# A change to a kernel

A Trainium2 kernel in Tile for eight cores. Each change is traced through the code before it is run; then its result is given, and at the end why.

## The inputs

From the reference program:

~~~python
kernel_name = 'mk_adaln_d1_jaxref_r8_6a9619'
_drawn_inputs = setup_float32
def setup_float32(seed: int=0):
    np.random.seed(seed)
    _w = jnp.asarray
    def _L0_attn_setup():
        import jax, jax.numpy as jnp
        import numpy as np
        EPS = 1.1920929e-07
        def _rms(x):
            return x * jax.lax.rsqrt(jnp.mean(x * x, axis=-1, keepdims=True) + EPS)
        key = jax.random.key(0)
        k0, k1, k2, k3 = jax.random.split(key, 4)
        B, S, D, DFF = (4, 256, 256, 1024)
        x = jax.random.normal(k0, (B, S, D), dtype=jnp.float32)
        w_qkv = jax.random.normal(k1, (3 * D, D), dtype=jnp.float32) * 0.02
        w_swiglu = jax.random.normal(k2, (2 * DFF, D), dtype=jnp.float32) * 0.02
        w_out = jax.random.normal(k3, (D, DFF), dtype=jnp.float32) * 0.02
        return {'x': x, 'w_qkv': w_qkv, 'w_swiglu': w_swiglu, 'w_out': w_out}
    _L0_attn_in = _L0_attn_setup()
    def _L0_ffn_setup():
        import jax, jax.numpy as jnp
        import numpy as np
        DIM_IN = 256
        DIM_HIDDEN = 1024
        key = jax.random.key(0)
        k_x, k_g, k_u, k_d = jax.random.split(key, 4)
        s_in = 1.0 / np.sqrt(DIM_IN)
        s_hid = 1.0 / np.sqrt(DIM_HIDDEN)
        x = jax.random.normal(k_x, (4, 256, DIM_IN), dtype=jnp.float32)
        w_gate = jax.random.uniform(k_g, (DIM_HIDDEN, DIM_IN), jnp.float32, -s_in, s_in)
        w_up = jax.random.uniform(k_u, (DIM_HIDDEN, DIM_IN), jnp.float32, -s_in, s_in)
        w_down = jax.random.uniform(k_d, (DIM_IN, DIM_HIDDEN), jnp.float32, -s_hid, s_hid)
        return {'x': x, 'w_gate': w_gate, 'w_up': w_up, 'w_down': w_down}
    _L0_ffn_in = _L0_ffn_setup()
    _L0_c = _w((lambda *s: np.random.randn(*s).astype(np.float32) * 0.05)(16, 256))
    _L0_wmod = _w((lambda *s: np.random.randn(*s).astype(np.float32) * 0.05)(256, 6 * 256) * 256 ** (-0.5))
    _d = {'L0_attn_x': _L0_attn_in['x'], 'L0_attn_w_qkv': _L0_attn_in['w_qkv'], 'L0_attn_w_swiglu': _L0_attn_in['w_swiglu'], 'L0_attn_w_out': _L0_attn_in['w_out'], 'L0_ffn_w_gate': _L0_ffn_in['w_gate'], 'L0_ffn_w_up': _L0_ffn_in['w_up'], 'L0_ffn_w_down': _L0_ffn_in['w_down'], 'L0_c': _L0_c, 'L0_wmod': _L0_wmod}
    _x0 = _d['L0_attn_x']
    _d['L0_attn_x'] = jax.random.normal(jax.random.fold_in(jax.random.key(0), 1), (16, 256, 256), dtype=_x0.dtype)
    del _x0
    return _d
def setup_float32(seed=0):
    import zlib
    import numpy as np
    out = dict(_drawn_inputs(seed))
    spreads = {}
    factors = {'L0_attn_w_qkv': 8.0,
     'L0_attn_w_swiglu': 8.0,
     'L0_attn_w_out': 8.0,
     'L0_ffn_w_gate': 5.331,
     'L0_ffn_w_up': 5.071,
     'L0_ffn_w_down': 5.069}
    for name, (base, spread) in spreads.items():
        noise = np.random.default_rng([zlib.crc32(name.encode()), seed]).standard_normal(out[name].shape)
        drawn = base * np.exp(spread * noise) if base else spread * noise
        out[name] = jnp.asarray(drawn.astype(out[name].dtype))
    for name, factor in factors.items():
        out[name] = (out[name] * factor).astype(out[name].dtype)
    return out
def setup_inputs():
    return {k: jnp.asarray(v).astype(jnp.bfloat16) for k, v in setup_float32(0).items()}
~~~

## The kernel

This version passes the check below.

~~~python
from contextlib import ExitStack
from concourse import mybir
import concourse.bass as bass
from concourse.libnrt import (
    PhysicalAddress,
    get_dma_mask_from_physical,
    logical_to_physical_core_id,
)
BF = mybir.dt.bfloat16
F32 = mybir.dt.float32
AF = mybir.ActivationFunctionType
OP = mybir.AluOpType
EPS_RMS = 1.1920929e-07
EPS_LN = 1e-05
GROUPS = [list(range(8))]
def input_shard_spec():
    ax = ("core_a", "core_b", "hbm")
    return {"L0_attn_x": (ax, None, None), "L0_c": (ax, None)}
def _send_to_root(arm):
    rank = arm.logical % 8
    root = logical_to_physical_core_id(
        arm.logical - rank, arm.node_id_4, trn_type="TRN2"
    )
    pa = PhysicalAddress.from_phys(root, node_id=arm.node_id_4)
    return pa, get_dma_mask_from_physical(arm.pa.phys, root)
def _arrivals_at_root(arm):
    root = arm.pa.phys
    total = 0
    for r in range(1, 8):
        src = logical_to_physical_core_id(
            arm.logical + r, arm.node_id_4, trn_type="TRN2"
        )
        total += bin(get_dma_mask_from_physical(src, root)).count("1")
    return total
def kernel(tc, ins, outs):
    nc = tc.nc
    x_d, c_d = ins["L0_attn_x"], ins["L0_c"]
    wqkv_d, wsw_d, wo_d = ins["L0_attn_w_qkv"], ins["L0_attn_w_swiglu"], ins["L0_attn_w_out"]
    wg_d, wu_d, wd_d = ins["L0_ffn_w_gate"], ins["L0_ffn_w_up"], ins["L0_ffn_w_down"]
    wmod_d = ins["L0_wmod"]
    out = outs[0]
    with ExitStack() as st:
        cst = st.enter_context(tc.sbuf_pool(name="cst", bufs=1))
        wk = st.enter_context(tc.sbuf_pool(name="wk", bufs=2))
        wk3 = st.enter_context(tc.sbuf_pool(name="wk3", bufs=3))
        ps = st.enter_context(tc.psum_pool(name="ps", bufs=7))
        ps1 = st.enter_context(tc.psum_pool(name="ps1", bufs=1))
        def bank(shape, dt=F32):
            return ps.tile(shape, dt, name="bank", tag="bank")
        def flat(t):
            return t.rearrange("p a b -> p (a b)")
        sched = st.enter_context(ExitStack())
        sched.enter_context(tc.manual_schedule())
        x_sb = [cst.tile([128, 2, 256], BF, name=f"x_sb{b}") for b in range(2)]
        wmod = cst.tile([128, 2, 1536], BF, name="wmod")
        c_sb = cst.tile([128, 2, 2], BF, name="c_sb")
        wm_v = wmod_d.rearrange("(p k) n -> p k n", p=128)
        def load_x(eng, b):
            eng.dma_start(out=x_sb[b][:], in_=x_d[b].rearrange("(t p) d -> p t d", p=128))
        def load_T(w_d, name):
            rows, cols = w_d.shape
            t = cst.tile([128, cols // 128, rows], BF, name=name)
            nc.sync.dma_start_transpose(out=t[:], in_=w_d[:, :])
            return t
        load_x(nc.sync, 0)
        nc.scalar.dma_start(out=c_sb[:], in_=c_d.rearrange("b (p k) -> p b k", p=128))
        nc.sync.dma_start(out=wmod[:, :, 0:512], in_=wm_v[:, :, 0:512])
        load_x(nc.scalar, 1)
        nc.scalar.preload_act_table_set("natural_log_exp_and_others")
        wqkvT = load_T(wqkv_d, "wqkvT")
        nc.scalar.dma_start(out=wmod[:, :, 512:1536], in_=wm_v[:, :, 512:1536])
        wswT = load_T(wsw_d, "wswT")
        woT = load_T(wo_d, "woT")
        wgT = load_T(wg_d, "wgT")
        wuT = load_T(wu_d, "wuT")
        wdT = load_T(wd_d, "wdT")
        ones = cst.tile([128, 512], BF, name="ones")
        nc.vector.memset(ones[:], 1.0)
        one = cst.tile([128, 1], F32, name="one")
        nc.vector.memset(one[:], 1.0)
        eps_ln = cst.tile([128, 1], F32, name="eps_ln")
        nc.vector.memset(eps_ln[:], EPS_LN)
        mhalf = cst.tile([128, 2], F32, name="mhalf")
        nc.vector.memset(mhalf[:], -0.5)
        ident = cst.tile([128, 128], BF, name="ident")
        nc.gpsimd.affine_select(
            out=ident[:], in_=ones[:, 0:128], pattern=[[1, 128]], compare_op=OP.is_equal,
            fill=0.0, base=0, channel_multiplier=-1,
        )
        tri = cst.tile([128, 256], BF, name="tri")
        nc.gpsimd.affine_select(
            out=tri[:], in_=ones[:, 0:256], pattern=[[1, 256]], compare_op=OP.is_ge,
            fill=0.0, base=0, channel_multiplier=-1,
        )
        small = ps1.tile([128, 512], F32, name="small")
        pm = small[:, 0:16].rearrange("p (f b) -> p f b", b=2)
        pss = small[:, 16:20].rearrange("p (b t) -> p b t", t=2)
        pwarm = small[:, 128:512]
        pgm = small[:, 32:40].rearrange("p (f b) -> p f b", b=2)
        def warm(n, wb):
            for _ in range(n):
                nc.tensor.matmul(
                    flat(wb)[:, 0:384], lhsT=ones[:, 0:128], rhs=ones[:, 0:384],
                    start=True, stop=True,
                )
        ec = cst.tile([128, 2, 2], F32, name="ec")
        sc = cst.tile([128, 2, 2], BF, name="sc")
        sc_lo = cst.tile([128, 2, 2], BF, name="sc_lo")
        gm = cst.tile([128, 4, 2], F32, name="gm")
        dg = cst.tile([128, 2, 2, 2, 128], BF, name="dg")
        mod = cst.tile([128, 8, 2], F32, name="mod")
        def silu_c1():
            nc.scalar.activation(ec[:], c_sb[:], AF.Exp, scale=-1.0)
        def silu_c2():
            nc.scalar.activation(ec[:], ec[:], AF.Ln, bias=one[:])
        def silu_c3():
            nc.scalar.activation(ec[:], ec[:], AF.Exp, scale=-1.0)
        def silu_c4():
            nc.vector.tensor_tensor(sc[:], ec[:], c_sb[:], OP.mult)
        def silu_c_lo():
            nc.gpsimd.tensor_tensor(ec[:], ec[:], c_sb[:], OP.mult)
            nc.gpsimd.tensor_tensor(sc_lo[:], ec[:], sc[:], OP.subtract)
        def mod_cols_mm(base, col):
            for f in range(4):
                for k in range(2):
                    nc.tensor.matmul(
                        pm[:, base + f, :], lhsT=wmod[:, k, col + f * 128 : col + (f + 1) * 128],
                        rhs=sc[:, :, k], start=(k == 0), stop=(k == 1),
                    )
        def mod_cols_ev(base):
            nc.vector.tensor_copy(mod[:, base : base + 2, :], pm[:, base : base + 2, :])
            nc.vector.tensor_scalar(
                mod[:, base + 2 : base + 4, :], pm[:, base + 2 : base + 4, :], 1.0, None, OP.add
            )
        def gate_cols():
            for f in range(4):
                col = (512 if f < 2 else 1280) + (f % 2) * 128
                for k in range(4):
                    nc.tensor.matmul(
                        pgm[:, f, :], lhsT=wmod[:, k % 2, col : col + 128],
                        rhs=(sc, sc_lo)[k // 2][:, :, k % 2], start=(k == 0), stop=(k == 3),
                    )
        gs, na, sg = (cst.tile([128, 4, 2], F32, name=n) for n in ("gs", "gna", "gsg"))
        def gate_cols_ev():
            nc.vector.tensor_copy(gs[:], pgm)
        def gate_fn():
            nc.vector.scalar_tensor_tensor(na[:], gs[:], -1.0, gs[:], OP.mult, OP.max)
            nc.vector.tensor_scalar(sg[:], gs[:], 0.0, 0.5, OP.is_ge, OP.subtract)
            nc.vector.scalar_tensor_tensor(gm[:], na[:], 0.25, sg[:], OP.max, OP.mult)
        def gate_diag(i, eng):
            for b in range(2):
                for d in range(2):
                    eng.tensor_scalar(
                        dg[:, i, b, d, :], ident[:], gm[:, 2 * i + d, b : b + 1], 2.0,
                        OP.mult, OP.mult,
                    )
        def gate_rows(i, pg):
            nc.tensor.matmul(
                pg[:], lhsT=ones[:, 0:128], rhs=dg[:, i].rearrange("p b d q -> p (b d q)"),
                start=True, stop=True,
            )
        def gate_ev(pg, i):
            gt = cst.tile([128, 2, 256], BF, name=f"gate{i}")
            if i == 0:
                nc.vector.tensor_copy(flat(gt[:]), pg[:])
            else:
                nc.scalar.activation(flat(gt[:]), pg[:], AF.Copy)
            return gt
        def prescale(wT, gt, b, name):
            o = cst.tile([128, 8, 256], BF, name=name)
            for h in range(0, 8, 4):
                nc.gpsimd.tensor_tensor(
                    o[:, h : h + 4, :], wT[:, h : h + 4, :],
                    gt[:, b : b + 1, :].to_broadcast([128, 4, 256]), OP.mult,
                )
            return o
        def ln_stats(src, tag):
            mv = wk.tile([128, 2, 2], F32, name="mv" + tag)
            for t in range(2):
                s6 = wk.tile([128, 6], F32, name=f"s6{t}" + tag)
                nc.vector.bn_stats(s6[:], src[t])
                nc.vector.bn_aggr(mv[:, t, :], s6[:])
            return mv
        def ln_apply(src, mv, rstd, tag):
            xn = wk.tile([128, 2, 256], BF, name="xn" + tag)
            for t in range(2):
                nc.vector.tensor_scalar(
                    xn[:, t, :], src[t], mv[:, t, 0:1], rstd[:, t : t + 1],
                    OP.subtract, OP.mult,
                )
            return xn
        def tr_half(pt, src, t):
            for d in range(2):
                nc.tensor.transpose(
                    pt[:, d, t * 128 : (t + 1) * 128],
                    src[:, t, d * 128 : (d + 1) * 128], ident[:],
                )
        def tr(src, split):
            if split:
                pt = [bank([128, 256], BF), bank([128, 256], BF)]
            else:
                p = bank([128, 2, 256], BF)
                pt = [p[:, d, :] for d in range(2)]
            for t in range(2):
                for d in range(2):
                    nc.tensor.transpose(
                        pt[d][:, t * 128 : (t + 1) * 128],
                        src[:, t, d * 128 : (d + 1) * 128], ident[:],
                    )
            return pt
        def ev_act(hT, pt, d, base, b):
            nc.scalar.activation(
                hT[:, d, :], pt[d][:, :], AF.Identity,
                bias=mod[:, base + d, b : b + 1], scale=mod[:, base + 2 + d, b : b + 1],
            )
        def ev_dve(hT, pt, d, base, b):
            nc.vector.tensor_scalar(
                hT[:, d, :], pt[d][:, :], mod[:, base + 2 + d, b : b + 1],
                mod[:, base + d, b : b + 1], OP.mult, OP.add,
            )
        class F:
            pass
        fr = [F(), F()]
        def f_bn(b, t):
            f = fr[b]
            if t == 0:
                f.mv = wk.tile([128, 2, 2], F32, name="mva")
                f.s6 = [wk.tile([128, 6], F32, name=f"s6a{i}") for i in range(2)]
            nc.vector.bn_stats(f.s6[t][:], x_sb[b][:, t, :])
        def f_ag(b, t):
            f = fr[b]
            nc.vector.bn_aggr(f.mv[:, t, :], f.s6[t][:])
        def f_rstd_pool(b):
            f = fr[b]
            f.rstd = wk.tile([128, 2], F32, name="rstda")
            nc.gpsimd.tensor_scalar(f.rstd[:], f.mv[:, :, 1], EPS_LN, None, OP.add)
            nc.gpsimd.tensor_tensor(f.rstd[:], f.rstd[:], mhalf[:], OP.pow)
        def f_rstd(b):
            f = fr[b]
            f.rstd = wk.tile([128, 2], F32, name="rstda")
            nc.scalar.activation(f.rstd[:], f.mv[:, :, 1], AF.Ln, bias=eps_ln[:])
            nc.scalar.activation(f.rstd[:], f.rstd[:], AF.Exp, scale=-0.5)
        def f_rstd_t(b, t, step):
            f = fr[b]
            if t == 0 and step == 0:
                f.rstd = wk.tile([128, 2], F32, name="rstda")
            r = f.rstd[:, t : t + 1]
            if step == 0:
                nc.scalar.activation(r, f.mv[:, t, 1:2], AF.Ln, bias=eps_ln[:])
            else:
                nc.scalar.activation(r, r, AF.Exp, scale=-0.5)
        def f_norm_t(b, t):
            f = fr[b]
            if t == 0:
                f.xn = wk.tile([128, 2, 256], BF, name="xna")
                f.hT = cst.tile([128, 2, 256], BF, name=f"hT{b}")
            nc.vector.tensor_scalar(
                f.xn[:, t, :], x_sb[b][:, t, :], f.mv[:, t, 0:1], f.rstd[:, t : t + 1],
                OP.subtract, OP.mult,
            )
        def f_norm(b):
            f_norm_t(b, 0)
            f_norm_t(b, 1)
        def f_tr(b):
            fr[b].pt = tr(fr[b].xn, b == 0)
        def f_sq(b, eng):
            f = fr[b]
            f.sq = wk.tile([128, 2, 256], BF, name="sq")
            eng.tensor_tensor(f.sq[:], f.hT[:], f.hT[:], OP.mult)
        def f_qk(b, t):
            f = fr[b]
            pq = bank([128, 512])
            for d in range(2):
                nc.tensor.matmul(
                    pq[:], lhsT=f.hT[:, d, t * 128 : (t + 1) * 128], rhs=wqkvT[:, d, 0:512],
                    start=(d == 0), stop=(d == 1),
                )
            if t == 0:
                f.pq = [pq]
                f.nq = [None, None]
                f.ms = [wk.tile([128, 2], F32, name=f"ms{i}") for i in range(2)]
                f.rs = wk.tile([128, 2, 3], F32, name="rs")
                f.e, f.w, f.wv = (wk.tile([128, 2, 256], BF, name=n) for n in ("e", "w", "wv"))
            else:
                f.pq.append(pq)
        def f_ss(b):
            f = fr[b]
            for t in range(2):
                for d in range(2):
                    nc.tensor.matmul(
                        pss[:, b, t : t + 1], lhsT=f.sq[:, d, t * 128 : (t + 1) * 128],
                        rhs=ones[:, 0:1], start=(d == 0), stop=(d == 1),
                    )
        def f_ah(b):
            f = fr[b]
            f.ah = wk.tile([128, 2], F32, name="ah")
            f.eh = wk.tile([128, 2], F32, name="eh")
            nc.vector.tensor_scalar(f.ah[:], pss[:, b, :], 1.0 / 256, EPS_RMS, OP.mult, OP.add)
            nc.vector.tensor_scalar(
                f.eh[:], pss[:, b, :], EPS_RMS / 256, EPS_RMS * EPS_RMS, OP.mult, OP.add
            )
        def f_v(b):
            f = fr[b]
            f.pv = bank([128, 2, 256])
            for t in range(2):
                for d in range(2):
                    nc.tensor.matmul(
                        f.pv[:, t, :], lhsT=f.hT[:, d, t * 128 : (t + 1) * 128],
                        rhs=wqkvT[:, d, 512:768], start=(d == 0), stop=(d == 1),
                    )
        def f_ms_act(b, t, i):
            f = fr[b]
            junk = wk.tile([128, 256], BF, name="junk")
            nc.scalar.activation(
                junk[:], f.pq[t][:, i * 256 : (i + 1) * 256], AF.Square, scale=1.0 / 16,
                accum_out=f.ms[t][:, i : i + 1],
            )
        def f_ms_dve(b, t, ii, mid=()):
            mid = list(mid)
            f = fr[b]
            mv = wk.tile([128, 2, 2], F32, name="mvq")
            s6 = [wk.tile([128, 6], F32, name=f"s6q{i}") for i in range(2)]
            for i in ii:
                nc.vector.bn_stats(s6[i][:], f.pq[t][:, i * 256 : (i + 1) * 256])
                if mid:
                    mid.pop(0)()
            for i in ii:
                nc.vector.bn_aggr(mv[:, i, :], s6[i][:])
            for i in ii:
                nc.vector.scalar_tensor_tensor(
                    f.ms[t][:, i : i + 1], mv[:, i, 0:1], mv[:, i, 0:1], mv[:, i, 1:2],
                    OP.mult, OP.add,
                )
        def f_rh(b):
            f = fr[b]
            nc.scalar.activation(f.rs[:, :, 2], f.ah[:], AF.Ln)
        def f_r(b, t):
            f = fr[b]
            nc.scalar.activation(f.rs[:, t, 0:2], f.ms[t][:], AF.Ln, bias=f.eh[:, t : t + 1])
            nc.scalar.activation(f.rs[:, t, :], f.rs[:, t, :], AF.Exp, scale=-0.5)
            nq = wk.tile([128, 1], F32, name=f"nq{t}")
            nc.scalar.activation(nq[:], f.rs[:, t, 0:1], AF.Copy, scale=-1.0)
            f.nq[t] = nq
        def f_r2(b):
            f = fr[b]
            for t in range(2):
                nc.scalar.activation(
                    f.rs[:, t, 0:2], f.ms[t][:], AF.Ln, bias=f.eh[:, t : t + 1]
                )
            nc.scalar.activation(f.rs[:], f.rs[:], AF.Exp, scale=-0.5)
            nq = wk.tile([128, 2], F32, name="nqb")
            nc.scalar.activation(nq[:], f.rs[:, :, 0], AF.Copy, scale=-1.0)
            f.nq = [nq[:, t : t + 1] for t in range(2)]
        def f_w(b, t):
            f = fr[b]
            nc.scalar.activation(f.w[:, t, :], f.pq[t][:, 256:512], AF.Exp, scale=f.rs[:, t, 1:2])
        def f_e(b, t):
            f = fr[b]
            nc.scalar.activation(f.e[:, t, :], f.pq[t][:, 0:256], AF.Exp, scale=f.nq[t][:])
        def f_exp(b, t):
            f_w(b, t)
            f_e(b, t)
        def f_wv(b, t):
            f = fr[b]
            nc.vector.scalar_tensor_tensor(
                f.wv[:, t, :], f.pv[:, t, :], f.rs[:, t, 2:3], f.w[:, t, :], OP.mult, OP.mult
            )
        def f_et(b, t):
            f = fr[b]
            if t == 0:
                f.pe_ = bank([128, 2, 256], BF)
                f.e1 = wk.tile([128, 2, 256], BF, name="e1")
            tr_half(f.pe_, f.e, t)
        def f_e1(b):
            f = fr[b]
            nc.vector.tensor_scalar(flat(f.e1[:]), flat(f.pe_[:]), 1.0, None, OP.add)
        def f_cum_alloc(b):
            fr[b].pw, fr[b].pkv = bank([128, 2, 256]), bank([128, 2, 256])
        def f_cum(b):
            f = fr[b]
            for d in range(2):
                ds_ = slice(d * 128, (d + 1) * 128)
                for src, dst in ((f.w, f.pw), (f.wv, f.pkv)):
                    nc.tensor.matmul(
                        dst[:, d, :], lhsT=src[:, 0, ds_], rhs=tri[:], start=True, stop=False
                    )
                    nc.tensor.matmul(
                        dst[:, d, 128:256], lhsT=src[:, 1, ds_], rhs=tri[:, 0:128],
                        start=False, stop=True,
                    )
        def f_den(b):
            f = fr[b]
            f.den = wk.tile([128, 2, 256], F32, name="den")
            for d in range(2):
                nc.vector.scalar_tensor_tensor(
                    f.den[:, d, :], f.pw[:, d, :], 1e-06, f.e1[:, d, :], OP.add, OP.mult
                )
        def f_rec(b):
            f = fr[b]
            ld = wk.tile([128, 2, 256], F32, name="ld")
            f.rec = wk.tile([128, 2, 256], F32, name="rec")
            for d in range(2):
                nc.scalar.activation(ld[:, d, :], f.den[:, d, :], AF.Ln)
            for d in range(2):
                nc.scalar.activation(f.rec[:, d, :], ld[:, d, :], AF.Exp, scale=-1.0)
        def f_y(b, d):
            f = fr[b]
            if d == 0:
                f.yT = cst.tile([128, 2, 256], BF, name=f"yT{b}")
            nc.vector.tensor_tensor(f.yT[:, d, :], f.pkv[:, d, :], f.rec[:, d, :], OP.mult)
        def glu_mm(inT, uT, uoff, gT, goff, jp):
            pu, pg = bank([128, 2, 256]), bank([128, 2, 256])
            for dst, wT, off in ((pg, gT, goff), (pu, uT, uoff)):
                for jj in range(2):
                    j = jp * 2 + jj
                    for d in range(2):
                        nc.tensor.matmul(
                            dst[:, jj, :], lhsT=wT[:, d, off + j * 128 : off + (j + 1) * 128],
                            rhs=inT[:, d, :], start=(d == 0), stop=(d == 1),
                        )
            return pu, pg
        def glu_ev(a, pp, jp):
            pu, pg = pp
            sg = wk3.tile([128, 512], BF, name="sgl")
            nc.scalar.activation(sg[:], flat(pg[:]), AF.Silu)
            nc.vector.tensor_tensor(
                flat(a[:, jp * 2 : jp * 2 + 2, :]), flat(pu[:]), sg[:], OP.mult
            )
        a1 = [cst.tile([128, 8, 256], BF, name=f"a1{b}") for b in range(2)]
        a2 = [cst.tile([128, 8, 256], BF, name=f"a2{b}") for b in range(2)]
        def s5_mm(b, jp):
            return glu_mm(fr[b].yT, wswT, 0, wswT, 1024, jp)
        def s5(b, jp):
            glu_ev(a1[b], s5_mm(b, jp), jp)
        def glu_ev2(a, pp, jp):
            pu, pg = pp
            for jj in range(2):
                sg = wk3.tile([128, 256], BF, name="sgh")
                nc.scalar.activation(sg[:], pg[:, jj, :], AF.Silu)
                nc.vector.tensor_tensor(a[:, jp * 2 + jj, :], pu[:, jj, :], sg[:], OP.mult)
        def s8_mm(b, jp):
            return glu_mm(fr[b].h2, wuT, 0, wgT, 0, jp)
        def s8(b, jp):
            glu_ev(a2[b], s8_mm(b, jp), jp)
        def s6_mm(b, order):
            f = fr[b]
            f.po = [bank([128, 256]) for _ in range(2)]
            f.x1 = cst.tile([128, 2, 256], BF, name=f"x1{b}")
            for t, js in order:
                ts = slice(t * 128, (t + 1) * 128)
                po = f.po[t]
                if js[0] == 0:
                    nc.tensor.matmul(
                        po[:], lhsT=ident[:], rhs=x_sb[b][:, t, :], start=True, stop=False
                    )
                    for d in range(2):
                        nc.tensor.matmul(
                            po[:, d * 128 : (d + 1) * 128], lhsT=f.hT[:, d, ts],
                            rhs=dg[:, 0, b, d, :], start=False, stop=False,
                        )
                for j in js:
                    nc.tensor.matmul(
                        po[:], lhsT=a1[b][:, j, ts], rhs=f.wo[:, j, :], start=False, stop=(j == 7)
                    )
        def s6_ev(b, t):
            f = fr[b]
            nc.scalar.activation(f.x1[:, t, :], f.po[t][:], AF.Copy)
        def ln2_st(b, t):
            f = fr[b]
            if t == 0:
                f.mv2 = wk.tile([128, 2, 2], F32, name="mvb")
            s6_ = wk.tile([128, 6], F32, name=f"s6b{t}")
            nc.vector.bn_stats(s6_[:], f.x1[:, t, :])
            nc.vector.bn_aggr(f.mv2[:, t, :], s6_[:])
        def ln2_rstd(b):
            f = fr[b]
            ve = wk.tile([128, 2], F32, name="ve")
            nc.gpsimd.tensor_scalar(ve[:], f.mv2[:, :, 1], EPS_LN, None, OP.add)
            f.rstd2 = wk.tile([128, 2], F32, name="rstdb")
            nc.gpsimd.tensor_tensor(f.rstd2[:], ve[:], mhalf[:], OP.pow)
        def ln2_xn(b):
            f = fr[b]
            f.xn2 = ln_apply([f.x1[:, t, :] for t in range(2)], f.mv2, f.rstd2, "b")
        def t2_mm(b):
            fr[b].pt2 = tr(fr[b].xn2, True)
        def t2_ev(b):
            f = fr[b]
            pt = f.pt2
            f.h2 = cst.tile([128, 2, 256], BF, name=f"h2T{b}")
            ev_act(f.h2, pt, 0, 4, b)
            ev_dve(f.h2, pt, 1, 4, b)
        fin = [None] * 4
        ov = out.rearrange("(r b) (t p) d -> b t p r d", r=8, p=128)
        def s9(b, t):
            f = fr[b]
            po = bank([128, 256])
            for j in range(8):
                nc.tensor.matmul(
                    po[:], lhsT=a2[b][:, j, t * 128 : (t + 1) * 128], rhs=f.wd[:, j, :],
                    start=(j == 0), stop=(j == 7),
                )
            o = cst.tile([128, 256], BF, name=f"fin{b}{t}")
            nc.vector.tensor_tensor(o[:], po[:], f.x1[:, t, :], OP.add)
            fin[2 * b + t] = o
        wb = bank([128, 2, 256])
        warm(11, wb[:])
        f_bn(0, 0)
        f_ag(0, 0)
        f_bn(0, 1)
        f_ag(0, 1)
        silu_c1()
        f_rstd_t(0, 0, 0)
        silu_c2()
        f_rstd_t(0, 0, 1)
        silu_c3()
        f_rstd_t(0, 1, 0)
        f_rstd_t(0, 1, 1)
        f_norm_t(0, 0)
        silu_c4()
        f_norm_t(0, 1)
        f_bn(1, 0)
        mod_cols_mm(0, 0)
        f_tr(0)
        mod_cols_ev(0)
        silu_c_lo()
        warm(2, wb[:])
        ev_act(fr[0].hT, fr[0].pt, 0, 0, 0)
        ev_dve(fr[0].hT, fr[0].pt, 1, 0, 0)
        f_bn(1, 1)
        f_sq(0, nc.gpsimd)
        f_ag(1, 0)
        f_ag(1, 1)
        f_rstd(1)
        f_qk(0, 0)
        f_qk(0, 1)
        f_norm(1)
        f_ms_act(0, 0, 0)
        f_ms_act(0, 0, 1)
        f_ss(0)
        f_tr(1)
        f_v(0)
        f_ms_dve(0, 1, (0, 1), [lambda: f_ah(0)])
        f_rh(0)
        f_r(0, 0)
        f_exp(0, 0)
        ev_dve(fr[1].hT, fr[1].pt, 0, 0, 1)
        ev_dve(fr[1].hT, fr[1].pt, 1, 0, 1)
        f_sq(1, nc.gpsimd)
        f_r(0, 1)
        f_exp(0, 1)
        f_wv(0, 0)
        f_qk(1, 0)
        f_qk(1, 1)
        f_v(1)
        gate_cols()
        f_ms_dve(1, 0, (0, 1), [lambda: f_wv(0, 1)])
        f_et(0, 0)
        f_et(0, 1)
        f_cum_alloc(0)
        warm(1, fr[0].pw[:])
        f_cum(0)
        f_ms_act(1, 1, 0)
        f_ms_act(1, 1, 1)
        gate_cols_ev()
        gate_fn()
        gate_diag(0, nc.gpsimd)
        gate_diag(1, nc.gpsimd)
        f_ss(1)
        f_ah(1)
        f_rh(1)
        f_r2(1)
        f_w(1, 0)
        f_w(1, 1)
        f_e1(0)
        f_den(0)
        mod_cols_mm(4, 768)
        f_e(1, 0)
        f_e(1, 1)
        f_wv(1, 0)
        f_wv(1, 1)
        f_rec(0)
        f_et(1, 0)
        f_et(1, 1)
        f_cum_alloc(1)
        warm(2, fr[1].pw[:])
        f_cum(1)
        pga = bank([128, 512])
        warm(3, pga[:].rearrange("p (a b) -> p a b", a=2))
        f_y(0, 0)
        f_y(0, 1)
        f_e1(1)
        f_den(1)
        gate_rows(0, pga)
        mod_cols_ev(4)
        pp = [s5_mm(0, 0)]
        f_rec(1)
        gates = [gate_ev(pga, 0)]
        f_y(1, 0)
        f_y(1, 1)
        nc.scalar.preload_act_table_set("silu_and_others")
        fr[0].wo = prescale(woT, gates[0], 0, "wo0")
        fr[1].wo = prescale(woT, gates[0], 1, "wo1")
        recv = [cst.tile([128, 8, 256], BF, name=f"recv{k}") for k in range(4)]
        pp.append(s5_mm(0, 1))
        pgb = bank([128, 512])
        gate_rows(1, pgb)
        glu_ev(a1[0], pp[0], 0)
        glu_ev(a1[0], pp[1], 1)
        gates.append(gate_ev(pgb, 1))
        s5(0, 2)
        s5(0, 3)
        s5(1, 0)
        s6_mm(0, [(0, range(8)), (1, range(8))])
        s6_ev(0, 0)
        ln2_st(0, 0)
        pp = s5_mm(1, 1)
        s6_ev(0, 1)
        ln2_st(0, 1)
        ln2_rstd(0)
        glu_ev(a1[1], pp, 1)
        fr[0].wd = prescale(wdT, gates[1], 0, "wd0")
        for i, w in enumerate((wqkvT, wswT, woT, wgT, wuT, wdT)):
            nc.gpsimd.tensor_copy(recv[0][:, 0, i : i + 1], w[:, 0, 0:1])
        coll = st.enter_context(ExitStack())
        cc = coll.enter_context(
            tc.collective(replica_groups=GROUPS, shared_outs=[r[:] for r in recv], sems=4)
        )
        pp = s5_mm(1, 2)
        ln2_xn(0)
        glu_ev(a1[1], pp, 2)
        pp = s5_mm(1, 3)
        t2_mm(0)
        glu_ev(a1[1], pp, 3)
        t2_ev(0)
        sp = [(0, range(6)), (1, range(6)), (0, range(6, 8)), (1, range(6, 8))]
        s6_mm(1, sp)
        pp = s8_mm(0, 0)
        s6_ev(1, 0)
        ln2_st(1, 0)
        s6_ev(1, 1)
        ln2_st(1, 1)
        ln2_rstd(1)
        fr[1].wd = prescale(wdT, gates[1], 1, "wd1")
        glu_ev(a2[0], pp, 0)
        pp = s8_mm(0, 1)
        ln2_xn(1)
        glu_ev(a2[0], pp, 1)
        pp = s8_mm(0, 2)
        t2_mm(1)
        glu_ev(a2[0], pp, 2)
        t2_ev(1)
        s8(0, 3)
        s8(1, 0)
        s9(0, 0)
        s9(0, 1)
        s8(1, 1)
        s8(1, 2)
        glu_ev2(a2[1], s8_mm(1, 3), 3)
        s9(1, 0)
        s9(1, 1)
        sched.close()
        for arm in tc.SwitchCoreId([mybir.EngineType.Pool, mybir.EngineType.SP]):
            rank = arm.logical % 8
            if rank == 0:
                cc.wait_entry_barrier(synchronizes=[recv[0][:]])
                for k in range(4):
                    cc.wait_inc(cc.sems[k], _arrivals_at_root(arm), acquire=[recv[k][:]])
                def own(k):
                    nc.sync.dma_start(out=ov[k // 2, k % 2][:, 0, :], in_=fin[k][:])
                def others(k):
                    nc.sync.dma_start(
                        out=ov[k // 2, k % 2][:, 1:8, :], in_=recv[k][:, 1:8, :]
                    )
                own(0), others(0), own(1), others(1), own(2), own(3), others(2), others(3)
            else:
                pa, mask = _send_to_root(arm)
                for k in range(4):
                    cc.remote_dma(
                        recv[k][:, rank, :], fin[k][:], remote_sem=cc.sems[k],
                        pid=pa.pnc, routing_id=pa.rid, dma_engine_mask=mask,
                    )
        coll.close()
~~~

## The check

Each version is built for the chip and then run in the instruction-level simulator with its race detector on. The run must end, and the outputs must be finite and agree with the reference within bounds. A version can fail by a data race, a semaphore race, a deadlock, NaN or inf, wrong values, a read of memory that it has not written, or a refusal by the build. The simulator fills memory that was never written with NaN and refuses most reads of bytes that still belong to an earlier tile. Tile gives a tile its slot at its first write; tiles of one tag take their slots in the order in which the code first writes them, while other ready work may be reordered; a deadlock over slots is found when the kernel is built. The race detector takes semaphore waits and drains, with what follows from them, as order. Queue order serves between TensorE's matmuls and transposes, except in the row-tile case below; on another engine it does not order a compute instruction's write after an earlier compute instruction's read, whatever the distance. It also counts as data races, when nothing orders them, two engines on one PSUM bank and 32-partition quadrant, reads included; two matmuls from different row tiles of one tiling mode into one bank and quadrant; and two Pool instructions in which different Q7 cores both read or both write the same 16 partitions, the cores being counted from each operand's start partition. A wait on an engine's compute instruction covers its earlier compute instructions. Most reads of SBUF or PSUM bytes last written under another tensor's name are refused, padding included.

## Change 1, to the kernel above

~~~diff
--- before.py
+++ after.py
@@ -65,8 +65,8 @@
         load_x(nc.sync, 0)
         nc.scalar.dma_start(out=c_sb[:], in_=c_d.rearrange("b (p k) -> p b k", p=128))
         nc.sync.dma_start(out=wmod[:, :, 0:512], in_=wm_v[:, :, 0:512])
+        nc.scalar.preload_act_table_set("natural_log_exp_and_others")
         load_x(nc.scalar, 1)
-        nc.scalar.preload_act_table_set("natural_log_exp_and_others")
         wqkvT = load_T(wqkv_d, "wqkvT")
         nc.scalar.dma_start(out=wmod[:, :, 512:1536], in_=wm_v[:, :, 512:1536])
         wswT = load_T(wsw_d, "wswT")
@@ -144,9 +144,12 @@
         def gate_cols_ev():
             nc.vector.tensor_copy(gs[:], pgm)
         def gate_fn():
-            nc.vector.scalar_tensor_tensor(na[:], gs[:], -1.0, gs[:], OP.mult, OP.max)
-            nc.vector.tensor_scalar(sg[:], gs[:], 0.0, 0.5, OP.is_ge, OP.subtract)
-            nc.vector.scalar_tensor_tensor(gm[:], na[:], 0.25, sg[:], OP.max, OP.mult)
+            g = nc.gpsimd
+            g.tensor_scalar(na[:], gs[:], -1.0, None, OP.mult)
+            g.tensor_tensor(na[:], na[:], gs[:], OP.max)
+            g.tensor_scalar(sg[:], gs[:], 0.0, 0.5, OP.is_ge, OP.subtract)
+            g.tensor_scalar(na[:], na[:], 0.25, None, OP.max)
+            g.tensor_tensor(gm[:], na[:], sg[:], OP.mult)
         def gate_diag(i, eng):
             for b in range(2):
                 for d in range(2):
@@ -261,8 +264,14 @@
         def f_norm(b):
             f_norm_t(b, 0)
             f_norm_t(b, 1)
-        def f_tr(b):
-            fr[b].pt = tr(fr[b].xn, b == 0)
+        def f_tr_alloc(b):
+            fr[b].pt = [bank([128, 256], BF), bank([128, 256], BF)]
+        def f_tr_t(b, t):
+            for d in range(2):
+                nc.tensor.transpose(
+                    fr[b].pt[d][:, t * 128 : (t + 1) * 128],
+                    fr[b].xn[:, t, d * 128 : (d + 1) * 128], ident[:],
+                )
         def f_sq(b, eng):
             f = fr[b]
             f.sq = wk.tile([128, 2, 256], BF, name="sq")
@@ -334,19 +343,17 @@
         def f_rh(b):
             f = fr[b]
             nc.scalar.activation(f.rs[:, :, 2], f.ah[:], AF.Ln)
+        def f_rln(b, t):
+            f = fr[b]
+            nc.scalar.activation(f.rs[:, t, 0:2], f.ms[t][:], AF.Ln, bias=f.eh[:, t : t + 1])
         def f_r(b, t):
             f = fr[b]
-            nc.scalar.activation(f.rs[:, t, 0:2], f.ms[t][:], AF.Ln, bias=f.eh[:, t : t + 1])
             nc.scalar.activation(f.rs[:, t, :], f.rs[:, t, :], AF.Exp, scale=-0.5)
             nq = wk.tile([128, 1], F32, name=f"nq{t}")
             nc.scalar.activation(nq[:], f.rs[:, t, 0:1], AF.Copy, scale=-1.0)
             f.nq[t] = nq
         def f_r2(b):
             f = fr[b]
-            for t in range(2):
-                nc.scalar.activation(
-                    f.rs[:, t, 0:2], f.ms[t][:], AF.Ln, bias=f.eh[:, t : t + 1]
-                )
             nc.scalar.activation(f.rs[:], f.rs[:], AF.Exp, scale=-0.5)
             nq = wk.tile([128, 2], F32, name="nqb")
             nc.scalar.activation(nq[:], f.rs[:, :, 0], AF.Copy, scale=-1.0)
@@ -395,14 +402,15 @@
                 nc.vector.scalar_tensor_tensor(
                     f.den[:, d, :], f.pw[:, d, :], 1e-06, f.e1[:, d, :], OP.add, OP.mult
                 )
-        def f_rec(b):
-            f = fr[b]
-            ld = wk.tile([128, 2, 256], F32, name="ld")
-            f.rec = wk.tile([128, 2, 256], F32, name="rec")
-            for d in range(2):
-                nc.scalar.activation(ld[:, d, :], f.den[:, d, :], AF.Ln)
-            for d in range(2):
-                nc.scalar.activation(f.rec[:, d, :], ld[:, d, :], AF.Exp, scale=-1.0)
+        def f_ld(b, d):
+            f = fr[b]
+            if d == 0:
+                f.ld = wk.tile([128, 2, 256], F32, name="ld")
+                f.rec = wk.tile([128, 2, 256], F32, name="rec")
+            nc.scalar.activation(f.ld[:, d, :], f.den[:, d, :], AF.Ln)
+        def f_rec(b, d):
+            f = fr[b]
+            nc.scalar.activation(f.rec[:, d, :], f.ld[:, d, :], AF.Exp, scale=-1.0)
         def f_y(b, d):
             f = fr[b]
             if d == 0:
@@ -503,7 +511,7 @@
             nc.vector.tensor_tensor(o[:], po[:], f.x1[:, t, :], OP.add)
             fin[2 * b + t] = o
         wb = bank([128, 2, 256])
-        warm(11, wb[:])
+        warm(10, wb[:])
         f_bn(0, 0)
         f_ag(0, 0)
         f_bn(0, 1)
@@ -519,81 +527,96 @@
         silu_c4()
         f_norm_t(0, 1)
         f_bn(1, 0)
+        f_tr_alloc(0)
+        f_tr_t(0, 0)
         mod_cols_mm(0, 0)
-        f_tr(0)
+        f_tr_t(0, 1)
         mod_cols_ev(0)
         silu_c_lo()
         warm(2, wb[:])
+        f_bn(1, 1)
         ev_act(fr[0].hT, fr[0].pt, 0, 0, 0)
         ev_dve(fr[0].hT, fr[0].pt, 1, 0, 0)
-        f_bn(1, 1)
-        f_sq(0, nc.gpsimd)
         f_ag(1, 0)
         f_ag(1, 1)
         f_rstd(1)
+        f_sq(0, nc.vector)
         f_qk(0, 0)
         f_qk(0, 1)
         f_norm(1)
         f_ms_act(0, 0, 0)
         f_ms_act(0, 0, 1)
         f_ss(0)
-        f_tr(1)
+        f_tr_alloc(1)
+        f_tr_t(1, 0)
+        f_tr_t(1, 1)
         f_v(0)
-        f_ms_dve(0, 1, (0, 1), [lambda: f_ah(0)])
+        f_ah(0)
         f_rh(0)
+        ev_act(fr[1].hT, fr[1].pt, 0, 0, 1)
+        f_ms_dve(0, 1, (0, 1), [lambda: ev_dve(fr[1].hT, fr[1].pt, 1, 0, 1)])
+        f_rln(0, 0)
         f_r(0, 0)
+        f_sq(1, nc.gpsimd)
         f_exp(0, 0)
-        ev_dve(fr[1].hT, fr[1].pt, 0, 0, 1)
-        ev_dve(fr[1].hT, fr[1].pt, 1, 0, 1)
-        f_sq(1, nc.gpsimd)
+        f_qk(1, 0)
+        f_qk(1, 1)
+        f_wv(0, 0)
+        f_rln(0, 1)
+        f_ms_act(1, 1, 0)
         f_r(0, 1)
         f_exp(0, 1)
-        f_wv(0, 0)
-        f_qk(1, 0)
-        f_qk(1, 1)
         f_v(1)
+        f_ss(1)
         gate_cols()
-        f_ms_dve(1, 0, (0, 1), [lambda: f_wv(0, 1)])
+        f_ms_dve(1, 0, (0, 1))
+        f_ah(1)
+        f_ms_act(1, 1, 1)
+        gate_cols_ev()
+        gate_fn()
+        gate_diag(0, nc.gpsimd)
+        gate_diag(1, nc.gpsimd)
+        f_wv(0, 1)
         f_et(0, 0)
         f_et(0, 1)
         f_cum_alloc(0)
         warm(1, fr[0].pw[:])
         f_cum(0)
-        f_ms_act(1, 1, 0)
-        f_ms_act(1, 1, 1)
-        gate_cols_ev()
-        gate_fn()
-        gate_diag(0, nc.gpsimd)
-        gate_diag(1, nc.gpsimd)
-        f_ss(1)
-        f_ah(1)
         f_rh(1)
+        f_rln(1, 0)
+        f_rln(1, 1)
         f_r2(1)
         f_w(1, 0)
         f_w(1, 1)
         f_e1(0)
         f_den(0)
+        f_ld(0, 0)
+        f_ld(0, 1)
+        f_rec(0, 0)
+        f_rec(0, 1)
         mod_cols_mm(4, 768)
+        f_wv(1, 0)
+        f_wv(1, 1)
         f_e(1, 0)
         f_e(1, 1)
-        f_wv(1, 0)
-        f_wv(1, 1)
-        f_rec(0)
-        f_et(1, 0)
-        f_et(1, 1)
         f_cum_alloc(1)
         warm(2, fr[1].pw[:])
         f_cum(1)
+        f_et(1, 0)
+        f_et(1, 1)
         pga = bank([128, 512])
-        warm(3, pga[:].rearrange("p (a b) -> p a b", a=2))
+        warm(2, pga[:].rearrange("p (a b) -> p a b", a=2))
+        gate_rows(0, pga)
         f_y(0, 0)
         f_y(0, 1)
         f_e1(1)
         f_den(1)
-        gate_rows(0, pga)
+        f_ld(1, 0)
+        f_ld(1, 1)
+        f_rec(1, 0)
+        f_rec(1, 1)
         mod_cols_ev(4)
         pp = [s5_mm(0, 0)]
-        f_rec(1)
         gates = [gate_ev(pga, 0)]
         f_y(1, 0)
         f_y(1, 1)
~~~

### Trace

1. The diff, hunk by hunk.
 - Start: `preload_act_table_set` moves ahead of `load_x(nc.scalar, 1)` on the Scalar queue.
 - `gate_fn`: two fused Vector ops and one plain one become five Pool ops on `na`, `sg`, `gm`.
 - `f_tr` becomes `f_tr_alloc` and `f_tr_t`; b=1 now takes two "bank" tiles instead of one.
 - `f_rln` is split out of `f_r` and `f_r2`.
 - `f_rec` becomes `f_ld(b, d)` and `f_rec(b, d)`.
 - `warm(11)` becomes `warm(10)`, and later `warm(3)` becomes `warm(2)`.
 - Main order: `f_sq(0)` goes to Vector, one evacuation of batch 1 goes to Scalar, and `f_ss(1)`, `f_ah`, `f_ms_act`, `f_wv`, `f_et(1)`, `f_cum(1)`, `gate_rows(0)` and the reciprocal steps move. Buffers: the seven "bank" slots, bank `small`, and `wk` tags with two slots.

2. Preload. The activations of this stretch are Exp, Ln, Identity, Square and Copy, under the same set name. `silu_and_others` is still preloaded after `f_rec(1, 1)`, the last Exp. The DMA of `x_sb[1]` has no operand in common with the table load. Nothing changes in value.

3. `gate_fn` on Pool: are the operands legal? `gs`, `na`, `sg` and `gm` are [128,4,2] F32 in SBUF; `pgm`, the PSUM source, is still read by `nc.vector.tensor_copy(gs[:], pgm)`. The Trainium skill's PSUM page bars Pool from PSUM, and no Pool op here names it. The ops are `tensor_scalar` and `tensor_tensor` with mult, max, is_ge and subtract. Pool `tensor_scalar` and `tensor_tensor` already occur in `f_rstd`-style and `gate_diag` code with other operations; the skill gives no list of ALU operations barred on Pool, so a small residue stays.

4. `gate_fn` in value. For gs = -0.1: na = 0.1, max(0.1, -0.1) = 0.1, sg = 0 - 0.5 = -0.5, na = max(0.1, 0.25) = 0.25, gm = -0.125. The old form gives max(0.1, 0.25) * -0.5 = -0.125. For gs = 0.4 both give 0.2. The in-place chains on `na` are read after write on one engine; the tiles are tracked, and Tile emits the waits. All five ops start at partition 0 with 128 partitions, so core k always handles its own 16 partitions.

5. `f_tr_t`: is anything read before it is written? `f_tr_t(0, 0)` needs `xn[:, 0, :]`, written by `f_norm_t(0, 0)`, and `ident`. `f_tr_t(0, 1)` needs `f_norm_t(0, 1)`, which also stands earlier. The transposes fill columns 0:128 and 128:256 of each `pt[d]`, so the later full-width evacuations find all 256 columns. `mod_cols_mm(0, 0)` between the halves writes `small`, another bank.
 For b=1, `ev_act` reads `pt[0]` and `ev_dve` reads `pt[1]`. With the old single tile two engines would have shared a bank; with two tiles the banks differ. Both need `mod[:, 0:4, :]`, evacuated earlier.

6. Is the rs chain whole? `f_rh(0)` follows `f_ah(0)`, which makes `ah` and `eh`. `f_rln(0, 0)` reads `ms[0]`, filled by `f_ms_act(0, 0, 0)` and `(0, 0, 1)`, and `eh[:, 0:1]`. `f_r(0, 0)` then takes Exp over `rs[:, 0, 0:3]`: columns 0 and 1 from `f_rln`, column 2 from `f_rh`. `f_rln(0, 1)` reads `ms[1]` from `f_ms_dve(0, 1, (0, 1), ...)`.
 For b=1, `f_rh(1)`, `f_rln(1, 0)` and `f_rln(1, 1)` fill all six columns before `f_r2(1)`. Their inputs are `f_ms_dve(1, 0)`, `f_ms_act(1, 1, 0)` and `(1, 1, 1)`, and `f_ah(1)`, all ahead. No column is left unwritten.

7. `mid` in `f_ms_dve(0, 1)`: the lambda runs once, after the first `bn_stats`; the second trip finds `mid` empty. It evacuates half d=1 of `hT1`, and `f_sq(1)`, `f_qk(1, 0)` and `f_v(1)` all follow it in the code.

8. Bank `small`: can a `start=True` wipe an open group? The PSUM page says it clears written-bits over the bank, not data. PE order is now `f_ss(0)`, `f_ss(1)`, `gate_cols`, `mod_cols_mm(4, 768)`. Each `f_ss` group is d=0,1 back to back, each gate group k=0..3, each modulation group k=0,1. No group is open across another's start.
 Collisions: `f_ah(1)` and `gate_cols_ev` read the bank on Vector after `gate_cols` on PE; the whole is one tile, so Tile's bank tracking orders the engines. `f_ah(0)` precedes `f_ss(1)`, and no Vector read waited on comes behind an instruction that needs the later PE write.

9. Slots of "bank": does a first write ever wait on something behind it?
 - `wb`, `pt0`, `pt1` take 3. `pq00`, `pq01` make 5; `hT0` being ready means the old pt pair has been read.
 - `f_tr_alloc(1)` adds two and `pv0` one: after `wb` and the old pair go, live are pq00, pq01, two pt, pv0 = 5.
 - `f_qk(1)` needs `hT1`, so the new pt pair is read by then: pq00, pq01, pv0, pq10, pq11 = 5. `pv1` makes 6.
 - `f_et(0)` needs `e`, which ends pq00 and pq01 after `f_exp(0, 1)`: pv0, pv1, pq10, pq11, pe0 = 5; pw0 and pkv0 make 7.
 - `f_cum_alloc(1)` needs two more. pv0 ends at `f_wv(0, 1)`, pe0 at `f_e1(0)`, pw0 at `f_den(0)`, pv1 at `f_wv(1, 1)`, pq1x at `f_e(1, ...)`. Every one stands earlier in code, and none needs `cum(1)`. pkv0 alone waits for `f_y(0)`, later on Vector.
 - `f_et(1)`: pkv0, pw1, pkv1, pe1 = 4. `pga` makes 5, and `s5_mm(0, 0)` needs at most 7.
 First-write order agrees: warming writes pw1, the cum writes pkv1, then pe1, then pga. No cycle appears.

10. Could engine order cross? Scalar runs `f_r2(1)`, `f_w(1, ...)`, `f_ld(0, ...)`, `f_rec(0, ...)`, `f_e(1, ...)`. `f_ld(0)` needs `f_den(0)`, which needs `cum(0)` and `f_e1(0)`; those need only batch 0's `w`, `wv`, `e`, done before. `cum(1)` needs `w` and `wv` of batch 1; Vector's `f_wv(1, ...)` stands after `f_den(0)` and needs `f_w(1)`, ahead of `f_ld(0)`. Later `f_ld(1, ...)` needs `f_den(1)`, which needs `f_e1(1)`, which needs `f_et(1)`; all precede. The chain only points backwards.

11. `wk` tags: `ld`, `rec`, `den`, `ah`, `eh`, `sq`, `e1` each have one tile per batch and two slots. `junk` has four short uses on Scalar, released by each write. `f_sq(0, nc.vector)` has one tensor named twice, from partition 0, so its inputs share a quadrant.

12. `gate_rows(0, pga)` moves ahead of `f_y`; it reads `dg[:, 0]`, written by Pool's `gate_diag(0)` earlier. `warm(2, pga)` precedes it with start and stop, and `gate_rows` starts anew over all 512 columns. The shorter warm still writes columns 0:384 of its own tile, which nobody reads before being overwritten.

13. Weighing: no fault stands. The riskiest new access is `f_cum_alloc(1)` taking pkv1 before `f_et(1)` while pkv0 is held; `f_e1(0)`, `f_den(0)` and `f_wv(1, 1)` ahead of it free the slots. The remaining doubt is the legality of the Pool operations. The forecast is a pass.

Verdict before the run: it passes the check (chance of passing: 88 in 100).

### Result

The version was refused by the build.

~~~text
AssertionError: tensor_tensor on nc.gpsimd: max with in0 dt.float32, in1 dt.float32 and out dt.float32 has no Pool-engine datapath: with a floating-point out the Pool engine runs only pow, or add, subtract and mult on floating-point inputs (neuron-cc: NCC_IBIR766 "the Pool engine only supports pow/add/subtract/mult for float TensorTensor", or NCC_IXCG966 / NCC_IXCG083 when in0 is a 32- or 64-bit integer); use nc.vector.tensor_tensor
~~~

## Trying a fix

The build refuses a `tensor_tensor` on `nc.gpsimd` with `max` and float32 operands: for a floating-point output the Pool engine runs only pow, add, subtract and mult there. The only such call is `g.tensor_tensor(na[:], na[:], gs[:], OP.max)` in `gate_fn`, which the change introduced in splitting the fused Vector op into a negation and a maximum. Every other Pool `tensor_tensor` printed uses mult, subtract or pow. A repair has to supply the absolute value from permitted operations. `sg` is 0.5 or -0.5 with the sign of `gs`, so `gs * sg` is exactly half the magnitude; doubling it and taking the scalar maximum with 0.25 gives the old `na`. This keeps the whole function on Pool, which moving the maximum to Vector would not.

~~~diff
--- before.py
+++ after.py
@@ -146,8 +146,7 @@
         def gate_fn():
             g = nc.gpsimd
-            g.tensor_scalar(na[:], gs[:], -1.0, None, OP.mult)
-            g.tensor_tensor(na[:], na[:], gs[:], OP.max)
             g.tensor_scalar(sg[:], gs[:], 0.0, 0.5, OP.is_ge, OP.subtract)
-            g.tensor_scalar(na[:], na[:], 0.25, None, OP.max)
+            g.tensor_tensor(na[:], gs[:], sg[:], OP.mult)
+            g.tensor_scalar(na[:], na[:], 2.0, 0.25, OP.mult, OP.max)
             g.tensor_tensor(gm[:], na[:], sg[:], OP.mult)
         def gate_diag(i, eng):
~~~

Both remaining `tensor_tensor` calls of `gate_fn` are mult, which the message permits. For gs = -0.1, `sg` is -0.5, the product 0.05, the maximum of 0.1 and 0.25 is 0.25, and `gm` is -0.125 as before. Five Pool operations become four, all from partition 0, with no new tile. The message limits only TensorTensor; a similar refusal of `is_ge` or `max` in a Pool `tensor_scalar` is the main risk, beside a fault in the reordered schedule. A pass is likelier. Chance of passing: 82 in 100.

The patched version passed the check.

The run confirms that the build accepts `gate_fn` in this form and that its outputs agree within bounds; the patched version was not run on a chip. The patch cures the fault for the check and keeps all of `gate_fn` on Pool, adding no order across engines. It gives up the separate negation and the two-tensor maximum. The passing run also bears out `is_ge` and the scalar `max` in Pool `tensor_scalar`.

## Why change 1 failed

The rule comes from the build's message: on Pool, legality goes by instruction, ALU operation and dtype together, so a legal instruction name does not vouch for its operation. Before the change, `nc.vector.scalar_tensor_tensor(na[:], gs[:], -1.0, gs[:], OP.mult, OP.max)` protected these lines, because the maximum of two tensors ran on Vector.

On a chip. The build refuses this version, so no program exists and nothing reaches a chip.

The trace in hindsight. Step 3 went wrong. It reached the right lines, but judged legality by instruction name: "Pool `tensor_scalar` and `tensor_tensor` already occur". It left the operation itself as "a small residue". Step 13's "no fault stands" is false for the same reason, and it ranks the slots of `f_cum_alloc(1)` above the Pool operations that failed.

The printed code offered a sharper test. The Pool `tensor_tensor` calls of the kernel that passes use mult (`silu_c_lo`, `prescale`, `f_sq`), subtract (`silu_c_lo`) and pow (`ln2_rstd`); none uses max. The new call was therefore without precedent there. Those calls show a gap, while the limit itself is the message's.

The doubt also had to be split by instruction. The patched version keeps `is_ge` with subtract, and max against an immediate, in Pool `tensor_scalar`, and it passed; the fault lay in the two-tensor form.

The arithmetic of step 4 is right, but it says nothing of legality. The column check of step 6 and the slot counts of step 9 hold. Step 8's list omits the earlier `mod_cols_mm(0, 0)` on `small`, which changes nothing.

To carry over. When float arithmetic moves from Vector to Pool, check each instruction together with its ALU operation and dtype: per this message, a Pool `tensor_tensor` with floating-point output runs only pow, or add, subtract and mult on floating-point inputs, while the patched version shows max against an immediate accepted in `tensor_scalar`.
